# A change to a kernel

A Trainium2 kernel in Tile for eight cores. Each change is traced through the code before it is run; then its result is given, and at the end why.

## The inputs

From the reference program:

~~~python
kernel_name = 'mk_adaln_d1_jaxref_r4_f0587b'
~~~

The reference program's inputs, by name, type and shape, before any split over the cores:

~~~text
L0_attn_x: bfloat16 [4, 2048, 256]
L0_attn_Wq: bfloat16 [256, 256]
L0_attn_bq: bfloat16 [256]
L0_attn_Wk: bfloat16 [256, 256]
L0_attn_bk: bfloat16 [256]
L0_attn_Wv: bfloat16 [256, 256]
L0_attn_bv: bfloat16 [256]
L0_attn_Wo: bfloat16 [256, 256]
L0_attn_bo: bfloat16 [256]
L0_attn_rel_key: bfloat16 [512, 16]
L0_ffn_gate_w: bfloat16 [8, 256]
L0_ffn_gate_b: bfloat16 [8]
L0_ffn_w1: bfloat16 [8, 256, 256]
L0_ffn_b1: bfloat16 [8, 256]
L0_ffn_w2: bfloat16 [8, 256, 256]
L0_ffn_b2: bfloat16 [8, 256]
L0_ffn_w3: bfloat16 [8, 256, 256]
L0_ffn_b3: bfloat16 [8, 256]
L0_c: bfloat16 [4, 256]
L0_wmod: bfloat16 [256, 1536]
~~~

## The kernel

This version passes the check below.

~~~python
from collections import deque
import concourse.bass as bass
import concourse.tile as tile
from concourse import mybir
AF = mybir.ActivationFunctionType
ALU = mybir.AluOpType
BF = mybir.dt.bfloat16
F32 = mybir.dt.float32
U32 = mybir.dt.uint32
I32 = mybir.dt.int32
PSUM = bass.MemoryType.PSUM
NT = 8
EPS = 1e-5
BIG = 3.0e38
def input_shard_spec():
    b = ("core_a", "core_b")
    return {"L0_attn_x": (b, None, None), "L0_c": (b, None)}
def bc(ap, axis, n):
    a = ap.unsqueeze(axis)
    shape = list(a.shape)
    shape[axis] = n
    return a.to_broadcast(shape)
class Sub:
    def __init__(self, ap):
        self.ap = ap
    def __getitem__(self, idx):
        return self.ap if idx == slice(None) else self.ap[idx]
def kernel(tc, ins, outs):
    nc = tc.nc
    V, S, G, PE = nc.vector, nc.scalar, nc.gpsimd, nc.tensor
    x = ins["L0_attn_x"]
    out = outs[0]
    rho_sp = nc.sync.partition_id() % 2
    rho_pool = nc.gpsimd.partition_id() % 2
    rho_dve = nc.vector.partition_id() % 2
    from contextlib import ExitStack
    with ExitStack() as es:
        pool = lambda name, bufs, **k: es.enter_context(tc.tile_pool(name=name, bufs=bufs, **k))
        cst = pool("cst", 1)
        wk = pool("wk", 2)
        pn = pool("pn", 2)
        pf = pool("pf", 24)
        psS = pool("psS", 3, space=PSUM)
        psM = pool("psM", 2, space=PSUM)
        tail = [False]
        def ps(shape, dt=F32, name="m"):
            if tail[0] and name[:2] == "pl":
                a = psS.tile([128, 2, 4, 128], F32, name=name, tag="s")
                n = 1
                for d in shape[1:]:
                    n *= d
                v = a[:, 0].rearrange("p a b -> p (a b)")[:, 0:n]
                if len(shape) == 4:
                    v = v.rearrange("p (a b c) -> p a b c", a=shape[1], b=shape[2])
                return Sub(v)
            return psM.tile(shape, dt, name=name, tag="m")
        ev = [nc.dram_tensor(f"ev{t}", [128, 8, 256], BF) for t in range(NT)]
        qd = [nc.dram_tensor(f"qd{t}", [128, 256], BF) for t in range(NT)]
        cwd = [nc.dram_tensor(f"cwd{t}", [8, 128], BF) for t in range(NT)]
        es.enter_context(tc.manual_schedule(engines={PE.engine, S.engine, G.engine}))
        xn = {}
        def load_x(t):
            a = wk.tile([128, 2, 256], BF, name="xn", tag="xn", bufs=3)
            nc.sync.dma_start(out=a[:], in_=x[0, 256 * t:256 * t + 256, :].rearrange("(b p) f -> p b f", p=128))
            xn[t] = a
        def load(nm, shape, src, pl=cst, eng=nc.sync, **kw):
            a = pl.tile(shape, BF, name=nm, **kw)
            eng.dma_start(out=a[:], in_=src)
            return a
        spm = tc.manual_schedule(engines={nc.sync.engine, V.engine})
        spm.__enter__()
        load_x(0)
        cT = load("cT", [128, 2], ins["L0_c"][0, :].rearrange("(k p) -> p k", p=128), eng=nc.scalar)
        wm_src = ins["L0_wmod"][:, :].rearrange("(k p) o -> p k o", p=128)
        wmc = [load("wmod0", [128, 2, 512], wm_src[:, :, 0:512], pf, nc.scalar, tag="F")]
        rk = ins["L0_attn_rel_key"]
        rkt = load("rkt", [128, 4, 16], rk[:, :].rearrange("(b p) d -> p b d", p=128))
        wsrc = lambda nm: ins["L0_attn_" + nm][:, :].rearrange("(k p) o -> p k o", p=128)
        Wk = load("Wk", [128, 2, 256], wsrc("Wk"))
        Wq = load("Wq", [128, 2, 256], wsrc("Wq"), eng=nc.scalar)
        bqT = load("bqT", [128, 2], ins["L0_attn_bq"][:].rearrange("(j p) -> p j", p=128), eng=nc.scalar)
        load_x(1)
        Wv = load("Wv", [128, 2, 256], wsrc("Wv"))
        NB = 34
        def wmod(k, lo, n):
            assert lo % 512 + n <= 512
            return wmc[lo // 512][:, k, lo % 512:lo % 512 + n]
        L, W = {}, {}
        def bulk_loads():
            stk = L['stk'] = cst.tile([NB, 128], BF, name="stk")
            nc.sync.dma_start(out=stk[0:16, :], in_=ins["L0_ffn_b1"][:, :].rearrange("e (k p) -> (e k) p", p=128))
            nc.sync.dma_start(out=stk[16:32, :], in_=ins["L0_ffn_b2"][:, :].rearrange("e (k p) -> (e k) p", p=128))
            nc.sync.dma_start(out=stk[32:34, :], in_=ins["L0_attn_bv"][:].rearrange("(k p) -> k p", p=128))
            for i in (1, 2):
                wmc.append(load(f"wmod{i}", [128, 2, 512], wm_src[:, :, 512 * i:512 * i + 512], pf, tag="F"))
            Wo = L['Wo'] = load("Wo", [128, 2, 256], wsrc("Wo"))
            bo = L['bo'] = load("bo", [128, 256], ins["L0_attn_bo"][None, :].to_broadcast([128, 256]))
            xo = L['xo'] = cst.tile([128, NT, 256], BF, name="xo")
            nc.sync.dma_start(
                out=xo[:].unsqueeze(2),
                in_=x[0].rearrange("(t n two) f -> n t two f", two=2, t=NT)[:, :, bass.ds(rho_sp, 1), :])
            load_x(2)
            gw = L['gw'] = load("gw", [8, 256], ins["L0_ffn_gate_w"][:, :])
            gb8 = L['gb8'] = load("gb8", [128, 8], ins["L0_ffn_gate_b"][None, :].to_broadcast([128, 8]))
            for i in (1, 2, 3):
                W[i] = cst.tile([128, 8, 2, 256], BF, name=f"w{i}")
                for e in range(0, 8, 2):
                    nc.sync.dma_start(out=W[i][:, e:e + 2],
                                      in_=ins[f"L0_ffn_w{i}"][e:e + 2].rearrange("e (k p) o -> p e k o", p=128))
            b3 = L['b3'] = load("b3", [8, 256], ins["L0_ffn_b3"][:, :])
        idf = cst.tile([128, 128], F32, name="idf")
        V.memset(idf[:], 1.0)
        G.affine_select(out=idf[:], in_=idf[:], pattern=[[-1, 128]], compare_op=ALU.is_equal, fill=0.0,
                        base=0, channel_multiplier=1)
        idb = cst.tile([128, 128], BF, name="idb")
        G.tensor_copy(idb[:], idf[:])
        mhalf = cst.tile([128, 2], F32, name="mhalf")
        V.memset(mhalf[:], -0.5)
        idf1 = cst.tile([128, 1], F32, name="idf1")
        V.memset(idf1[:], 1.0)
        RTp = cst.tile([128, 832], BF, name="RTp")
        V.memset(RTp[:], 0.0)
        V.memset(RTp[:, bass.ds(160 + rho_dve, 1)], 0.0)
        sel8 = cst.tile([128, 8, 8, 16], BF, name="sel8")
        ii = cst.tile([128, 1], I32, name="ii")
        G.iota(ii[:], pattern=[[0, 1]], base=0, channel_multiplier=1)
        i4 = cst.tile([128, 16, 8], I32, name="i4")
        G.iota(i4[:], pattern=[[0, 16], [1, 8]], base=0, channel_multiplier=0)
        G.tensor_copy(sel8[:], bc(idb[:].rearrange("p (i d) -> p i d", d=16), 2, 8))
        def late_early():
            W0 = cst.tile([128, 130], F32, name="W0")
            G.memset(W0[:], 1.0)
            G.affine_select(out=W0[:], in_=W0[:], pattern=[[1, 130]], compare_op=ALU.is_ge, fill=0.0,
                            base=0, channel_multiplier=-1)
            G.tensor_copy(msk[:], W0[:, bass.ds(rho_pool, 64, 2)])
            for b0, b1 in ((0, 2), (2, 16)):
                G.memset(Vh[:, b0:b1, :, 16:17], 1.0)
                G.memset(Vh[:, b0:b1, 16, 0:16], 0.0)
            G.iota(iota8[:], pattern=[[1, 8]], base=0, channel_multiplier=0, allow_small_or_imprecise_dtypes=True)
        msk = cst.tile([128, 64], BF, name="msk")
        Kt = cst.tile([128, 2, 2048], BF, name="Kt")
        Vt = cst.tile([128, 16, 17 * 17], BF, name="Vt")
        Vh = Vt[:].rearrange("p b (h d) -> p b h d", d=17)
        iota8 = cst.tile([128, 8], F32, name="iota8")
        silb = cst.tile([128, 2], BF, name="silb")
        mA = cst.tile([128, 4], F32, name="mA")
        T = cst.tile([128, 768], BF, name="T")
        QZ, B8 = {}, {}
        def modmm(p, lo, n):
            for m in range(n):
                for k in range(2):
                    PE.matmul(p[:, m:m + 1], wmod(k, lo + 128 * m, 128), silb[:, k:k + 1],
                              start=(k == 0), stop=(k == 1))
        def ln(srcs, dst, t0=False):
            nb = len(srcs)
            mv = wk.tile([128, nb, 2], F32, name="mv", tag="mv", bufs=3)
            for b in range(nb):
                st = wk.tile([128, 6], F32, name="st", tag="st", bufs=4)
                V.bn_stats(st[:], srcs[b])
                V.bn_aggr(mv[:, b, :], st[:])
            ve = wk.tile([128, nb], F32, name="ve", tag="ve", bufs=3)
            rs = wk.tile([128, nb], F32, name="rs", tag="rs", bufs=3)
            G.tensor_scalar(ve[:], mv[:, :, 1], EPS, None, ALU.add)
            G.tensor_tensor(rs[:], ve[:], mhalf[:, 0:nb], ALU.pow)
            def fin():
                for b in range(nb):
                    V.tensor_scalar(dst[b], srcs[b], mv[:, b, 0:1], rs[:, b:b + 1], ALU.subtract, ALU.mult)
            return fin
        def make_qz(t, Q):
            QZ[t] = wk.tile([128, 2, 2, 128], BF, name="QZ", tag="QZ")
            for c in range(2):
                V.tensor_scalar(QZ[t][:, c], Q[:], par[:, c:c + 1], None, ALU.mult)
        def load_b8(t):
            B8[t] = wk.tile([128, 4, 2, 2, 128], BF, name="B8", tag="B8")
            for c in range(8):
                nc.sync.dma_start(out=B8[t][16 * c:16 * c + 16].rearrange("p r c j n -> p (r c) (j n)"),
                                  in_=qd[t][:, :].rearrange("(h d) x -> d h x", d=16))
        def mask_b8(t):
            v = B8[t][:].rearrange("p r c j n -> p (r c j) n")
            for i in range(2):
                V.tensor_tensor(v[:, 8 * i:8 * i + 8], v[:, 8 * i:8 * i + 8], bc(mask8[:], 1, 8), ALU.mult)
        def proj_tasks(t):
            st = {}
            early = t < 3
            def a():
                if t + 2 < NT and t > 0:
                    load_x(t + 2)
                xh = wk.tile([128, 2, 256], BF, name="xh", tag="xh")
                st["fin"] = ln([xn[t][:, b, :] for b in range(2)], [xh[:, b, :] for b in range(2)])
                st["xh"] = xh
            def a2():
                st["fin"]()
            def b():
                xh = st["xh"]
                p = ps([128, 2, 2, 128], BF, name="pxT")
                for k in range(2):
                    for b in range(2):
                        PE.transpose(p[:, k, b, :], xh[:, b, 128 * k:128 * k + 128], idb[:])
                hT = wk.tile([128, 2, 256], BF, name="hT", tag="hT")
                for k in range(2):
                    src = p[:, k].rearrange("p b n -> p (b n)")
                    if early and k == 1:
                        S.activation(hT[:, k, :], src, AF.Identity, bias=mA[:, k:k + 1], scale=mA[:, 2 + k:3 + k])
                    else:
                        V.tensor_scalar(hT[:, k, :], src, mA[:, 2 + k:3 + k], mA[:, k:k + 1], ALU.mult, ALU.add)
                hq = wk.tile([128, 2, 128], BF, name="hq", tag="hq")
                V.tensor_copy(hq[:], hT[:, :, bass.ds(rho_dve, 128, 2)])
                st["hT"], st["hq"] = hT, hq
            def kk():
                hT = st["hT"]
                p = ps([128, 2, 256], name="pK")
                for j in range(2):
                    for k in range(2):
                        PE.matmul(p[:, j, :], Wk[:, k, 128 * j:128 * j + 128], hT[:, k, :],
                                  start=(k == 0), stop=(k == 1))
                if early:
                    S.copy(Kt[:, :, 256 * t:256 * t + 256], p[:])
                else:
                    V.tensor_copy(Kt[:, :, 256 * t:256 * t + 256], p[:])
            def q():
                hq = st["hq"]
                p = ps([128, 2, 128], name="pQ")
                for j in range(2):
                    for k in range(2):
                        PE.matmul(p[:, j, :], Wq[:, k, 128 * j:128 * j + 128], hq[:, k, :], start=(k == 0), stop=(k == 1))
                Q = wk.tile([128, 2, 128], BF, name="Q", tag="Q")
                V.tensor_tensor(Q[:], p[:], bc(bqT[:], 2, 128), ALU.add)
                st["Q"] = Q
                make_qz(t, Q)
            def s8(r):
                def f():
                    if r == 0:
                        B8[t] = wk.tile([128, 4, 2, 2, 128], BF, name="B8", tag="B8")
                    p = ps([128, 2, 256], name="pS8")
                    for c in range(2):
                        PE.matmul(p[:, c, :], sel8[:, 2 * r + c].rearrange("p a d -> p (a d)"),
                                  st["Q"][:].rearrange("p j n -> p (j n)"), start=True, stop=True)
                    src = p[:].rearrange("p c (j n) -> p (c j) n", j=2)
                    dst = B8[t][:, r].rearrange("p c j n -> p (c j) n")
                    if r % 2 == t % 2:
                        S.copy(dst, src)
                        src = dst
                    V.tensor_tensor(dst, src, bc(mask8[:], 1, 4), ALU.mult)
                return f
            def s8d():
                nc.sync.dma_start(out=qd[t][:, :], in_=st["Q"][:].rearrange("p j n -> p (j n)"))
                load_b8(t)
            def s8m():
                mask_b8(t)
            def v():
                hT = st["hT"]
                p = ps([128, 2, 256], name="pV")
                for b in range(2):
                    for k in range(2):
                        PE.matmul(p[:, b, :], hT[:, k, 128 * b:128 * b + 128], Wv[:, k, :],
                                  start=(k == 0), stop=(k == 1))
                (S.copy if early else V.tensor_copy)(Vh[:, 2 * t:2 * t + 2, 0:16, 0:16], p[:].rearrange("p b (h d) -> p b h d", h=16))
            def qs():
                nc.sync.dma_start(out=qd[t][:, :], in_=st["Q"][:].rearrange("p j n -> p (j n)"))
            if t < 2:
                return [(a, 0.0), (a2, 0.0), (b, 0.3), (q, .3)], [(kk, .55), (s8(0), .27), (s8(1), .27), (v, .55), (s8(2), .27), (s8(3), .27), (qs, 0.)]
            return [(a, 0.0), (a2, 0.0), (b, 0.3), (q, .3), (s8d, 0.)], [(kk, .55), (v, .55), (s8m, 0.)]
        PN, PF = {}, {}
        deferred = []
        def steps(t):
            nn = min(5, 2 * t + 1)
            far = [("far", kb) for kb in range(2 * t - 4)]
            near = [("half", nn)] + [("near", d) for d in range(nn - 1, -1, -1)]
            return far + near if t < NT - 1 else far[:4] + near + far[4:]
        def scores(t, kind, i, rowmax=None, mxT=None):
            s = [psS.tile([128, 2, 4, 128], F32, name="s", tag="s") for _ in range(2)]
            if kind == "far":
                ops = [(i, slice(0, 128), slice(0, 128))]
            else:
                ops = [(2 * t + u - i, slice(64 * u, 64 * u + 64), slice(64 - 64 * u, 128 - 64 * u))
                       for u in ([1] if kind == "half" else [1, 0])]
            bias = kind == "near" or (kind == "half" and i <= 4)
            def rel(X):
                for a in range(8):
                    w0 = 640 - 16 * a - 128 * i
                    for r in (2 * X, 2 * X + 1):
                        o = s[X][:, r % 2].rearrange("p m (u n) -> p m u n", u=2)
                        b = B8[t][:, r].rearrange("p c j (u n) -> p (c j) u n", u=2)
                        if kind == "half":
                            o, b = o[:, :, 0], b[:, :, 1]
                        else:
                            b = b[:, :, ::-1]
                        PE.matmul(o[..., 8 * a:8 * a + 8], T[:, w0:w0 + 128], b[..., 8 * a:8 * a + 8],
                                  start=(X == 0 and a == 0), stop=(X == 1), skip_group_check=True)
            if bias:
                rel(0)
            for j in range(2):
                for kb, qs, os in ops:
                    for r in range(4):
                        PE.matmul(s[r // 2][:, r % 2].rearrange("p (c j) n -> p c j n", c=2)[:, :, j, os],
                                  Kt[32 * r:32 * r + 32, j, 128 * kb:128 * kb + 128],
                                  QZ[t][32 * r:32 * r + 32, :, j, qs],
                                  start=(j == 0 and kb == ops[0][0] and not (bias and r < 2)),
                                  stop=not (bias and r >= 2), tile_position=(32 * r, 0), skip_group_check=True)
            if bias:
                rel(1)
            safe = rowmax is not None or mxT is not None
            if mxT is not None:
                for r in range(4):
                    for m in range(4):
                        o = s[r // 2][:, r % 2, m]
                        w = mxT[:]
                        if kind == "half":
                            o, w = o[:, 0:64], w[:, 64:128]
                        elif kind == "near":
                            o = o.rearrange("p (u n) -> p u n", u=2)
                            w = w.rearrange("p (u n) -> p u n", u=2)[:, ::-1]
                        PE.matmul(o, D["nsel"][:, 4 * r + m:4 * r + m + 1].to_broadcast([32, 128]), w,
                                  start=False, stop=True, skip_group_check=True)
            if safe and kind == "near" and i == 0:
                for r in range(4):
                    v = s[r // 2][:, r % 2].rearrange("p m (u n) -> p (m u) n", u=2)
                    V.tensor_tensor(v, v, bc(D["negm"][:], 1, 8), ALU.add)
            if rowmax is not None:
                for r in range(4):
                    a, b = rowmax[r][:], s[r // 2][:, r % 2]
                    if kind == "half":
                        a, b = a[:, :, 64:128], b[:, :, 0:64]
                    elif kind == "near":
                        a = a.rearrange("p m (u n) -> p m u n", u=2)[:, :, ::-1]
                        b = b.rearrange("p m (u n) -> p m u n", u=2)
                    V.tensor_tensor(a, a, b, ALU.max)
                return
            for X in range(2):
                if kind == "far":
                    pt = pf.tile([128, 8, 128], BF, name="F", tag="F")
                    PF.setdefault((t, i), []).append(pt)
                    S.activation(pt[:].rearrange("p a n -> p (a n)"), s[X][:].rearrange("p r m n -> p (r m n)"),
                                 AF.Exp, scale=0.25)
                    continue
                if (t, X) not in PN:
                    PN[t, X] = pn.tile([128, 8, 6 * 128], BF, name="N", tag="N")
                dst = PN[t, X]
                src = s[X][:].rearrange("p r m n -> p (r m) n")
                if kind == "half":
                    S.activation(dst[:, :, 128 * i + 64:128 * i + 128], src[:, :, 0:64], AF.Exp, scale=0.25)
                else:
                    S.activation(dst[:, :, 128 * i + 64:128 * i + 192], src, AF.Exp, scale=0.25)
                    if i == 0 and not safe:
                        v = dst[:, :, 64:192].rearrange("p a (u n) -> p a u n", u=2)
                        deferred.append(lambda v=v: V.tensor_tensor(v, v, bc(bc(msk[:], 1, 2), 1, 8), ALU.mult))
        OT = {}
        def pv_mm(t, kbs, o, ms, first):
            top = 2 * t + 1
            for kb in kbs:
                qs = slice(64, 128) if kb == top else slice(0, 128)
                for m in ms:
                    for r in range(4):
                        h = 8 * (m % 2) + 2 * r + m // 2
                        if kb < 2 * t - 4:
                            mov = PF[t, kb][r // 2][:, 4 * (r % 2) + m, :]
                        else:
                            sl = 128 * (top - kb)
                            mov = PN[t, r // 2][:, 4 * (r % 2) + m, sl + qs.start:sl + 128]
                        PE.matmul(o[32 * r:32 * r + 32, m - ms[0], qs], Vt[:, kb, 17 * h:17 * h + 32], mov,
                                  start=(first and m == ms[0]), stop=True,
                                  tile_position=(0, 32 * r), skip_group_check=True)
                first = False
        def pv_chunk(t, kbs, st, first, last):
            def g():
                if first:
                    st["o"] = ps([128, 4, 128], name="pO")
                pv_mm(t, kbs, st["o"], [0, 1, 2, 3], first)
                if last:
                    OT[t] = wk.tile([128, 4, 128], BF, name="OT", tag="OT")
                    V.tensor_copy(OT[t][:, 0:2], st["o"][:, 0:2])
                    S.copy(OT[t][:, 2:4], st["o"][:, 2:4])
            return g, .22 + .27 * len(kbs)
        def pv_tasks(t):
            st = {}
            def f(m):
                def g():
                    if m == 0:
                        OT[t] = wk.tile([128, 4, 128], BF, name="OT", tag="OT")
                    st["o"] = ps([128, 1, 128], name="pO")
                    pv_mm(t, range(2 * t + 2), st["o"], [m], True)
                    V.tensor_copy(OT[t][:, m], st["o"][:, 0])
                return g, .22 + .066 * (2 * t + 2)
            return [f(m) for m in range(4)]
        D = {}
        def late_consts():
            def a():
                p = ps([128, NB], BF, name="pst")
                PE.transpose(p[:], stk[:], idb[0:NB, 0:NB])
                bT = cst.tile([128, NB], BF, name="bT")
                V.tensor_copy(bT[:], p[:])
                D["bT"] = bT
                p = ps([128, 4], name="pmB")
                modmm(p, 768, 4)
                mB = cst.tile([128, 4], F32, name="mB")
                V.tensor_copy(mB[:, 0:2], p[:, 0:2])
                V.tensor_scalar(mB[:, 2:4], p[:, 2:4], 1.0, None, ALU.add)
                D["mB"] = mB
            def gate(nm, lo):
                def f():
                    p = ps([128, 256], name="pg")
                    for k in range(2):
                        PE.matmul(p[:], silb[:, k:k + 1].to_broadcast([128, 128]), wmod(k, lo, 256),
                                  start=(k == 0), stop=(k == 1))
                    s = wk.tile([128, 256], F32, name="gs", tag="gs", bufs=1)
                    V.tensor_scalar(s[:], p[:], 0.0, None, ALU.is_ge)
                    g = cst.tile([128, 256], F32, name=nm)
                    V.scalar_tensor_tensor(g[:], p[:], 0.25, s[:], ALU.max, ALU.mult)
                    V.tensor_scalar(s[:], p[:], 0.0, None, ALU.is_lt)
                    a = wk.tile([128, 256], F32, name="gabs", tag="gabs", bufs=1)
                    V.scalar_tensor_tensor(a[:], p[:], -0.25, s[:], ALU.min, ALU.mult)
                    G.tensor_tensor(g[:], g[:], a[:], ALU.add)
                    D[nm] = g
                return f
            def b():
                bT = D["bT"]
                p = ps([128, 256], name="pbo")
                for k in range(2):
                    PE.matmul(p[:], bT[:, 32 + k:33 + k].to_broadcast([128, 128]), Wo[:, k, :],
                              start=(k == 0), stop=(k == 1))
                s = wk.tile([128, 256], F32, name="bos", tag="gs", bufs=1)
                V.tensor_tensor(s[:], p[:], bo[:], ALU.add)
                D["gbo"] = cst.tile([128, 256], F32, name="gbo")
                V.tensor_tensor(D["gbo"][:], s[:], D["ga"][:], ALU.mult)
                p = ps([128, 2, 8], BF, name="pgw")
                for k in range(2):
                    PE.transpose(p[:, k, :], gw[:, 128 * k:128 * k + 128], idb[0:8, 0:8])
                D["gwT"] = cst.tile([128, 2, 8], F32, name="gwT")
                V.tensor_copy(D["gwT"][:], p[:])
            return [(a, .6), (gate("ga", 512), .3), (b, .4), (gate("gb", 1280), .3)]
        def late_moe():
            def a():
                bT = D["bT"]
                nb1 = cst.tile([128, 8, 2], BF, name="nb1")
                V.tensor_scalar(nb1[:].rearrange("p e k -> p (e k)"), bT[:, 0:16], -1.0, None, ALU.mult)
                D["nb1"] = nb1
                p = ps([128, 8, 2], name="pb2")
                for e in range(8):
                    for m in range(2):
                        for k in range(2):
                            PE.matmul(p[:, e, m:m + 1], W[2][:, e, k, 128 * m:128 * m + 128],
                                      bT[:, 2 * e + k:2 * e + k + 1], start=(k == 0), stop=(k == 1))
                b2p = cst.tile([128, 8, 2], F32, name="b2p")
                V.tensor_tensor(b2p[:].rearrange("p e m -> p (e m)"), p[:].rearrange("p e m -> p (e m)"),
                                bT[:, 16:32], ALU.add)
                nb2 = cst.tile([128, 8, 2], F32, name="nb2")
                V.tensor_scalar(nb2[:], b2p[:], -1.0, None, ALU.mult)
                D["nb2"] = nb2
                ZB = cst.tile([128, 8, 2, 8], BF, name="ZB")
                G.memset(ZB[:], 0.0)
                for e in range(8):
                    G.tensor_copy(ZB[:, e, :, e], b2p[:, e, :])
                D["ZB"] = ZB
            def b():
                p = ps([8, 256], name="pb3")
                for e in range(8):
                    for k in range(2):
                        PE.matmul(p[:], D["ZB"][:, e, k, :], W[3][:, e, k, :],
                                  start=(e == 0 and k == 0), stop=(e == 7 and k == 1))
                b3p = cst.tile([8, 256], BF, name="b3p")
                V.tensor_tensor(b3p[:], p[:], b3[:], ALU.add)
                D["b3p"] = b3p
            return [(a, 1.8), (b, 1.7)]
        X2, H2, CWB, CWT = {}, {}, {}, {}
        def post_tasks(t):
            st = {}
            def a():
                p = ps([128, 2, 2, 4, 32], BF, name="pOt")
                for m in range(4):
                    PE.transpose(p[:, m // 2, m % 2].rearrange("p r c -> p (r c)"), OT[t][:, m, :], idb[:])
                rl = wk.tile([128, 2, 2, 4], F32, name="rl", tag="rl")
                V.reciprocal(rl[:].rearrange("p c j r -> p (c j) r"), p[:, :, :, :, 16].rearrange("p c j r -> p (c j) r"))
                at = wk.tile([128, 2, 4, 2, 16], BF, name="at", tag="at")
                for j in range(2):
                    V.tensor_tensor(at[:, j].rearrange("p r c d -> p c r d"), p[:, :, j, :, 0:16],
                                    bc(rl[:, :, j], 3, 16), ALU.mult)
                st["at"] = at
                if "okall" in D:
                    rlf = rl[:].rearrange("p c j r -> p (c j r)")
                    ok = wk.tile([128, 16], F32, name="ok", tag="ok")
                    G.tensor_scalar(ok[:], rlf, 1e-28, None, ALU.is_ge)
                    okh = wk.tile([128, 16], F32, name="okh", tag="okh")
                    G.tensor_scalar(okh[:], rlf, 1e28, None, ALU.is_le)
                    G.tensor_tensor(ok[:], ok[:], okh[:], ALU.mult)
                    G.tensor_tensor(D["okall"][:], D["okall"][:], ok[:], ALU.mult)
                xb = wk.tile([128, 256], F32, name="xb", tag="xb")
                G.tensor_tensor(xb[:], xo[:, t, :], D["gbo"][:], ALU.add)
                st["xb"] = xb
            def b():
                af = st["at"][:].rearrange("p j r c d -> p (j r c d)")
                p = ps([128, 2, 128], BF, name="paT")
                for k in range(2):
                    PE.transpose(p[:, k, :], af[:, 128 * k:128 * k + 128], idb[:])
                aT = wk.tile([128, 2, 128], BF, name="aT", tag="aT")
                V.tensor_copy(aT[:], p[:])
                st["aT"] = aT
            def c():
                p = ps([128, 256], name="pWo")
                for k in range(2):
                    PE.matmul(p[:], st["aT"][:, k, :], Wo[:, k, :], start=(k == 0), stop=(k == 1))
                tmp = wk.tile([128, 256], F32, name="tmp", tag="tmp", bufs=1)
                V.tensor_tensor(tmp[:], p[:], D["ga"][:], ALU.mult)
                X2[t] = wk.tile([128, 256], F32, name="x2", tag="x2", bufs=6)
                V.tensor_tensor(X2[t][:], tmp[:], st["xb"][:], ALU.add)
                xh = wk.tile([128, 256], F32, name="xh2", tag="xh2")
                st["fin"] = ln([X2[t][:]], [xh[:]])
                st["xh"] = xh
            def c2():
                st["fin"]()
            def d():
                p = ps([128, 2, 128], name="ph2")
                for k in range(2):
                    PE.transpose(p[:, k, :], st["xh"][:, 128 * k:128 * k + 128], idf[:])
                h32 = wk.tile([128, 2, 128], F32, name="h32", tag="h32")
                for k in range(2):
                    V.tensor_scalar(h32[:, k, :], p[:, k, :], D["mB"][:, 2 + k:3 + k], D["mB"][:, k:k + 1],
                                    ALU.mult, ALU.add)
                g0, n, _ = grp[t]
                if t == g0:
                    H2[g0] = wk.tile([128, 2, 256], BF, name="h2T", tag="h2T", bufs=3)
                G.tensor_copy(H2[g0][:, :, 128 * (t - g0):128 * (t - g0) + 128], h32[:])
                st["h32"] = h32
            def e():
                p = ps([128, 8], name="pgate")
                for k in range(2):
                    PE.matmul(p[:], st["h32"][:, k, :], D["gwT"][:, k, :], start=(k == 0), stop=(k == 1))
                lg = wk.tile([128, 8], F32, name="lg", tag="lg")
                V.tensor_tensor(lg[:], p[:], gb8[:], ALU.add)
                mx = wk.tile([128, 8], F32, name="mx", tag="mx")
                V.max(mx[:], lg[:])
                nm = wk.tile([128, 1], F32, name="nm", tag="nm")
                V.tensor_scalar(nm[:], mx[:, 0:1], -1.0, None, ALU.mult)
                ix = wk.tile([128, 8], U32, name="ix", tag="ix")
                V.max_index(ix[:], mx[:], lg[:])
                ixf = wk.tile([128, 2], F32, name="ixf", tag="ixf")
                V.tensor_copy(ixf[:], ix[:, 0:2])
                st.update(lg=lg, nm=nm, ixf=ixf)
            def e1():
                lg, nm, ixf = st["lg"], st["nm"], st["ixf"]
                ex = wk.tile([128, 8], F32, name="ex", tag="ex")
                sm = wk.tile([128, 1], F32, name="sm", tag="sm")
                S.activation(ex[:], lg[:], AF.Exp, bias=nm[:], accum_out=sm[:])
                st.update(ex=ex, sm=sm, ixf=ixf)
            def e2():
                ex, sm, ixf = st["ex"], st["sm"], st["ixf"]
                rc = wk.tile([128, 1], F32, name="rc", tag="rc")
                V.reciprocal(rc[:], sm[:])
                pr = wk.tile([128, 2], F32, name="pr", tag="pr")
                V.tensor_scalar(pr[:], ex[:, 0:2], rc[:], None, ALU.mult)
                c1 = wk.tile([128, 8], F32, name="c1", tag="c1")
                V.tensor_scalar(c1[:], iota8[:], ixf[:, 0:1], pr[:, 0:1], ALU.is_equal, ALU.mult)
                c2 = wk.tile([128, 8], F32, name="c2", tag="c2")
                V.tensor_scalar(c2[:], iota8[:], ixf[:, 1:2], pr[:, 1:2], ALU.is_equal, ALU.mult)
                cw = wk.tile([128, 8], BF, name="cw", tag="cw")
                V.tensor_tensor(cw[:], c1[:], c2[:], ALU.add)
                st["cw"] = cw
            def f():
                p = ps([8, 128], BF, name="pcw")
                PE.transpose(p[:], st["cw"][:], idb[:])
                CWT[t] = wk.tile([8, 128], BF, name="cwT", tag="cwT", bufs=8)
                V.tensor_copy(CWT[t][:], p[:])
                g0, n, _ = grp[t]
                if t == g0:
                    CWB[g0] = wk.tile([128, 8, 256], BF, name="cwb", tag="cwb", bufs=2)
                nc.sync.dma_start(out=cwd[t][:, :], in_=CWT[t][:])
                nc.sync.dma_start(out=CWB[g0][:, :, 128 * (t - g0):128 * (t - g0) + 128],
                                  in_=cwd[t][:, :].unsqueeze(0).to_broadcast([128, 8, 128]))
            def g():
                if grp[t][0] + grp[t][1] == t + 1:
                    moe.extend(moe_tasks(grp[t][0]))
            return [(a, .4), (b, .2), (c, .3), (c2, 0.), (d, .5), (e, .2), (e1, 0.), (e2, 0.), (f, .1), (g, 0.)]
        grp = {}
        for g0, n in ((0, 2), (2, 2), (4, 2), (6, 1), (7, 1)):
            for t in range(g0, g0 + n):
                grp[t] = (g0, n, 2 // n)
        def moe_tasks(t0):
            _, n, ne = grp[t0]
            nt = 128 * n
            h1, h2 = {}, {}
            def layer(i, e0, src):
                p = ps([128, ne, 2, nt], name=f"pl{i}")
                for ee in range(ne):
                    for m in range(2):
                        for k in range(2):
                            PE.matmul(p[:, ee, m, :], W[i][:, e0 + ee, k, 128 * m:128 * m + 128], src(ee, k),
                                      start=(k == 0), stop=(k == 1))
                return p[:].rearrange("p e m n -> p (e m) n")
            def relu(dst, p, nb, e0):
                V.tensor_tensor(dst[:].rearrange("p e m n -> p (e m) n"), p,
                                bc(nb[:, e0:e0 + ne, :].rearrange("p e m -> p (e m)"), 2, nt), ALU.max)
            def l1(e0):
                def f():
                    p = layer(1, e0, lambda ee, k: H2[t0][:, k, 0:nt])
                    h1[e0] = wk.tile([128, ne, 2, nt], BF, name="h1", tag="h1", bufs=4)
                    relu(h1[e0], p, D["nb1"], e0)
                return f
            def l2(e0):
                def f():
                    p = layer(2, e0, lambda ee, k: h1[e0][:, ee, k, :])
                    hh = wk.tile([128, ne, 2, nt], BF, name="hh", tag="hh", bufs=2)
                    relu(hh, p, D["nb2"], e0)
                    h2[e0] = wk.tile([128, ne, 2, nt], BF, name="h2", tag="h2", bufs=9)
                    G.tensor_tensor(h2[e0][:], hh[:], bc(CWB[t0][:, e0:e0 + ne, 0:nt], 2, 2), ALU.mult)
                return f
            st = {}
            def l3(t, part):
                ts = slice(128 * (t - t0), 128 * (t - t0) + 128)
                def f():
                    if part == 0:
                        st[t] = ps([128, 256], name="pl3")
                    p = st[t]
                    for e in range(4 * part, 4 * part + 4):
                        for k in range(2):
                            PE.matmul(p[:], h2[e // ne * ne][:, e % ne, k, ts], W[3][:, e, k, :],
                                      start=(e == 0 and k == 0), stop=False)
                    if part == 0:
                        return
                    PE.matmul(p[:], CWT[t][:], D["b3p"][:], start=False, stop=True)
                    y = wk.tile([128, 256], F32, name="y", tag="y", bufs=1)
                    V.tensor_tensor(y[:], p[:], D["gb"][:], ALU.mult)
                    mine = wk.tile([128, 256], BF, name="mine", tag="mine")
                    V.tensor_tensor(mine[:], y[:], X2[t][:], ALU.add)
                    st["mine", t] = mine
                return f
            def send(t):
                def f():
                    cc = cur[0]
                    inc = cc.remote_dma_broadcast_einops(ev[t][:, :, :], st["mine", t][:], remote_sem=cc.sems[t],
                                                         repeat="R p f -> S p R f")
                    cc.wait_inc(cc.sems[t], inc, acquire=[ev[t][:, :, :]])
                    nc.sync.dma_start(
                        out=out[:, 256 * t:256 * t + 256, :].rearrange("b (p r) f -> p b r f", r=2),
                        in_=ev[t][:, :, :].rearrange("p (b r) f -> p b r f", r=2))
                return f
            C = .46
            E = list(range(0, 8, ne))
            q = [(l1(E[0]), C), (l1(E[1]), C)]
            for i in range(2, len(E)):
                q += [(l1(E[i]), C), (l2(E[i - 2]), C)]
            q += [(l2(E[-2]), C), (l2(E[-1]), C)]
            for t in range(t0, t0 + n):
                q += [(l3(t, 0), .9), (l3(t, 1), .95), (send(t), 0.)]
            return q
        th = cst.tile([128, 2], F32, name="th")
        S.activation(th[:], cT[:], AF.Tanh, scale=0.5)
        sil = cst.tile([128, 2], F32, name="sil")
        pr0, pr1 = proj_tasks(0), proj_tasks(1)
        pr0, qr0 = pr0
        pr1, qr1 = pr1
        i2 = cst.tile([128, 1], I32, name="i2")
        V.tensor_scalar(i2[:], ii[:], 4, 1, ALU.logical_shift_right, ALU.bitwise_and)
        par = cst.tile([128, 2], F32, name="par")
        for c in range(2):
            V.tensor_scalar(par[:, c:c + 1], i2[:], c, None, ALU.is_equal)
        i3 = cst.tile([128, 1], I32, name="i3")
        V.tensor_scalar(i3[:], ii[:], 4, None, ALU.logical_shift_right)
        mask8 = cst.tile([128, 128], BF, name="mask8")
        V.tensor_tensor(mask8[:], i3[:].to_broadcast([128, 128]), i4[:].rearrange("p a b -> p (a b)"), ALU.is_equal)
        pr0[0][0]()
        NTd = wk.tile([128, 4, 8, 16], BF, name="NTd", tag="NTd", bufs=1)
        V.tensor_copy(NTd[:], bc(rkt[:], 2, 8))
        p = ps([128, 4, 128], BF, name="pT")
        for b in range(4):
            PE.transpose(p[:, b, :], NTd[:, b].rearrange("p a d -> p (a d)"), idb[:])
        R0c = cst.tile([128, 1], F32, name="R0c")
        V.tensor_copy(R0c[:], p[:, 0, 0:1])
        V.tensor_scalar(RTp[:, bass.ds(160 + rho_dve, 512)], p[:].rearrange("p b n -> p (b n)"), R0c[:], None,
                        ALU.subtract)
        for c in range(8):
            nc.sync.dma_start(out=T[16 * c:16 * c + 16, :], in_=RTp[16 * c:16 * c + 16, 31 - 2 * c:799 - 2 * c])
        V.tensor_scalar(sil[:], th[:], 1.0, 0.5, ALU.add, ALU.mult)
        V.tensor_tensor(silb[:], sil[:], cT[:], ALU.mult)
        p = ps([128, 4], name="pmA")
        modmm(p, 0, 4)
        V.tensor_copy(mA[:, 0:2], p[:, 0:2])
        V.tensor_scalar(mA[:, 2:4], p[:, 2:4], 1.0, None, ALU.add)
        pr0[1][0]()
        pr0[2][0]()
        pr0[3][0]()
        qr0[0][0]()
        for i in (1, 2, 4, 5):
            qr0[i][0]()
        bulk_loads()
        stk, Wo, bo, xo, gw, gb8, b3 = (L[n] for n in ('stk', 'Wo', 'bo', 'xo', 'gw', 'gb8', 'b3'))
        pr1[0][0]()
        pr1[1][0]()
        spm.__exit__(None, None, None)
        late_early()
        D["okall"] = cst.tile([128, 16], F32, name="okall")
        G.memset(D["okall"][:], 1.0)
        flags = cst.tile([128, 8, 16], BF, name="flags")
        evs = [ev[t][:, :, :] for t in range(NT)]
        ccx = tc.collective(replica_groups=[list(range(8))], shared_outs=evs + [flags[:]], sems=NT + 1)
        cur = [ccx.__enter__()]
        moe, pv, proj, proj2, late, chains = deque(), deque(), deque(), deque(), deque(), []
        proj.extend(pr1[2:])
        proj.append(qr0[3])
        proj.append(qr0[6])
        proj.extend(qr1)
        pend2 = []
        BUDGET = {"far": 1.85, "half": 1.7, "near": .85}
        lock = [False]
        used = [0.0]
        def run(q):
            f, c = q.popleft()
            f()
            used[0] += c
        def run_moe():
            run(moe)
            if moe and moe[0][1] == .95:
                run(moe)
        def run_posts():
            for ch in chains[:2]:
                if ch:
                    run(ch)
                while ch and ch[0][1] == 0. and len(ch) == 1:
                    run(ch)
            while chains and not chains[0]:
                chains.pop(0)
        def exact():
            tail[0] = False
            del D["okall"]
            PN.clear()
            PF.clear()
            ccx = tc.collective(replica_groups=[list(range(8))], shared_outs=evs, sems=NT)
            cur[0] = ccx.__enter__()
            negm = D["negm"] = wk.tile([128, 64], F32, name="negm", tag="negm", bufs=1)
            V.tensor_scalar(negm[:], msk[:], 1.0, BIG, ALU.subtract, ALU.mult)
            nsel = D["nsel"] = wk.tile([32, 16], BF, name="nsel", tag="nsel", bufs=1)
            V.tensor_tensor(nsel[:], idb[0:32, 0:16], idb[0:32, 16:32], ALU.add)
            V.tensor_scalar(nsel[:], nsel[:], -1.0, None, ALU.mult)
            for t in range(NT):
                Q = wk.tile([128, 2, 128], BF, name="Q", tag="Q")
                nc.sync.dma_start(out=Q[:].rearrange("p j n -> p (j n)"), in_=qd[t][:, :])
                make_qz(t, Q)
                load_b8(t)
                mask_b8(t)
                M = [pf.tile([128, 4, 128], F32, name="M", tag="F") for _ in range(4)]
                for r in range(4):
                    V.memset(M[r][:], -BIG)
                for kind, arg in steps(t):
                    scores(t, kind, arg, rowmax=M)
                mx = wk.tile([128, 16], F32, name="rmax", tag="rmax", bufs=1)
                for r in range(4):
                    p = ps([128, 4, 128], name="pM")
                    for m in range(4):
                        PE.transpose(p[:, m, :], M[r][:, m, :], idf[:])
                    V.tensor_reduce(mx[:, 4 * r:4 * r + 4], p[:], mybir.AxisListType.X, ALU.max)
                hl = wk.tile([128, 2, 16], BF, name="hl", tag="hl", bufs=1)
                V.tensor_copy(hl[:, 0], mx[:])
                V.tensor_tensor(hl[:, 1], mx[:], hl[:, 0], ALU.subtract)
                p = ps([32, 128], BF, name="pmT")
                PE.transpose(p[:], hl[:].rearrange("p a h -> p (a h)"), idb[:])
                mxT = wk.tile([32, 128], BF, name="mxT", tag="cwT", bufs=8)
                V.tensor_copy(mxT[:], p[:])
                for kind, arg in steps(t):
                    scores(t, kind, arg, mxT=mxT)
                for f, _ in pv_tasks(t) + post_tasks(t):
                    f()
                while moe:
                    run(moe)
            ccx.__exit__(None, None, None)
        last_avail, last_st, last_done = [], {}, [0]
        for t in range(NT):
            todo = steps(t)
            nfar = max(0, 2 * t - 4)
            if t > 0:
                pv.extend(pv_tasks(t - 1))
                proj2.extend(pend2)
                pend2 = []
                if t + 1 < NT:
                    a, b = proj_tasks(t + 1)
                    proj.extend(a)
                    if 2 < t + 1 < NT - 1:
                        pend2 = b
                    else:
                        proj.extend(b)
            if t == 2:
                late.extend(late_consts())
            if t == 3:
                late.extend(late_moe())
            for i, (kind, arg) in enumerate(todo):
                used[0] = 0.0
                if kind != "far":
                    if pv:
                        for f in deferred:
                            f()
                        deferred.clear()
                        while pv:
                            run(pv)
                        chains.append(deque(post_tasks(t - 1)))
                    while proj2 and t > 0:
                        run(proj2)
                used[0] = 0.0
                late_ops, deferred[:] = deferred[:], []
                scores(t, kind, arg)
                for f in late_ops:
                    f()
                left = len(todo) - i
                budget = BUDGET[kind]
                if proj2:
                    run(proj2)
                if pv and (i > 0 or nfar < 4):
                    run(pv)
                    while pv and len(pv) > nfar - 1 - i:
                        run(pv)
                    if not pv:
                        chains.append(deque(post_tasks(t - 1)))
                for _ in range(-(-len(proj) // left) if t or i else 0):
                    run(proj)
                if len(proj2) > 2:
                    run(proj2)
                if t == NT - 1 and left <= 4:
                    n = -(-len(last_avail) // left)
                    kbs, last_avail = last_avail[:n], last_avail[n:]
                    f, c = pv_chunk(t, kbs, last_st, last_done[0] == 0, False)
                    f()
                    used[0] += c
                    last_done[0] += 1
                if t == NT - 1:
                    top = 2 * t + 1
                    last_avail.extend({"far": [arg], "half": [], "near": [top - 1 - arg] + ([top] if arg == 0 else [])}[kind])
                if late:
                    run(late)
                if t >= 3 or t == 2 and not late:
                    run_posts()
                while moe and "b3p" in D and used[0] + .5 * moe[0][1] < budget and (t < NT - 1 or sum(c for _, c in moe) > 6):
                    run_moe()
            for q in (proj, late):
                while q:
                    run(q)
        for f in deferred:
            f()
        t = NT - 1
        pv_chunk(t, last_avail, last_st, last_done[0] == 0, True)[0]()
        last = deque(post_tasks(t))
        chains.append(last)
        tail[0] = True
        def send_flags():
            okb = wk.tile([128, 16], BF, name="okb", tag="okb", bufs=1)
            G.tensor_copy(okb[:], D["okall"][:])
            inc = cur[0].remote_dma_broadcast_einops(flags[:], okb[:], remote_sem=cur[0].sems[NT], repeat="R p f -> S p R f")
            cur[0].wait_inc(cur[0].sems[NT], inc, acquire=[flags[:]])
        last.insert(1, (send_flags, 0.))
        while chains or moe:
            run_posts()
            used[0] = 0.0
            while moe and used[0] < .9:
                run_moe()
        okm = wk.tile([128, 1], F32, name="okm", tag="okm", bufs=1)
        V.tensor_reduce(okm[:], flags[:], mybir.AxisListType.XY, ALU.min)
        p = ps([1, 1], name="pok")
        PE.matmul(p[:], okm[:], idf1[:], start=True, stop=True)
        bad = wk.tile([1, 1], I32, name="bad", tag="bad", bufs=1)
        V.tensor_scalar(bad[:], p[:], 127.5, None, ALU.is_lt)
        ccx.__exit__(None, None, None)
        rv = nc.values_load(bad[:], min_val=0, max_val=1)
        with tc.If(rv > 0):
            exact()
~~~

## The check

Each version is built for the chip and then run in the instruction-level simulator with its race detector on. The run must end, and the outputs must be finite and agree with the reference within bounds. A version can fail by a data race, a semaphore race, a deadlock, NaN or inf, wrong values, a read of memory that it has not written, or a refusal by the build. The simulator fills memory that was never written with NaN and refuses most reads of bytes that still belong to an earlier tile. Tile gives a tile its slot at its first write; tiles of one tag take their slots in the order in which the code first writes them, while other ready work may be reordered; a deadlock over slots is found when the kernel is built.

## Change 1, to the kernel above

~~~diff
--- before.py
+++ after.py
@@ -852,7 +852,7 @@
         p = ps([1, 1], name="pok")
         PE.matmul(p[:], okm[:], idf1[:], start=True, stop=True)
         bad = wk.tile([1, 1], I32, name="bad", tag="bad", bufs=1)
-        V.tensor_scalar(bad[:], p[:], 127.5, None, ALU.is_lt)
+        V.tensor_scalar(bad[:], p[:], 1000.0, None, ALU.is_lt)
         ccx.__exit__(None, None, None)
         rv = nc.values_load(bad[:], min_val=0, max_val=1)
         with tc.If(rv > 0):
~~~

### Trace

1. The single hunk alters the immediate in `V.tensor_scalar(bad[:], p[:], 127.5, None, ALU.is_lt)` to 1000.0. It touches `bad` ([1,1] I32, tag "bad") and reads the psM tile `pok`. No shape, tag, bank, semaphore or index changes.

2. The value in `p`. Each `ok` entry is a product of `is_ge` and `is_le` results, so 0 or 1. `okm` is a min over `flags`, at most 1. `PE.matmul(p[:], okm[:], idf1[:], start=True, stop=True)` sums 128 partitions, so p is at most 128. Before: 128 < 127.5 gives 0 on good data. Now 128 < 1000 always gives 1. The value stays inside `max_val=1`.

3. Consequence: `with tc.If(rv > 0): exact()` is taken on all eight cores. No core is left outside the second collective, so no peer waits alone. The body was already built in the passing version, because the If is a runtime branch; slots, space and operand legality are unchanged. What remains is whether `exact()` executes correctly.

4. Do the inputs of `exact()` survive? Kt, Vt, T, W, msk, mask8, par and idf live in `cst` under distinct names. `qd[t]` is written by `qs` for t = 0, 1 and by `s8d` for t = 2..7, so all eight are written before `nc.sync.dma_start(out=Q..., in_=qd[t][:, :])`. `load_b8` fills all 128 partitions in eight 16-row pieces, then `mask_b8` masks all 16 rows of v. Nothing is unwritten.

5. Pass one, t = 0: `steps` gives half 1, near 0. M is memset to -3e38. Half updates columns 64:128 from s columns 0:64; near reverses u on M, so M is in natural query order. At near 0, `negm` = (msk-1)*3e38 is 0 or -3e38; adding a score of modest size stays finite. Does a masked lane spoil the maximum? The transpose and `tensor_reduce` max see at least one allowed key per query, so no.

6. Pass two: `hl` holds high and low bf16 parts of mx, transposed to 32 rows, a*16+h. `nsel` column 4r+m has -1 at rows h and 16+h, so the matmul subtracts mx to about 16 bits. `w` uses 64:128 for half and reversed u for near, matching s. With `start=False` it adds to columns already written in that bank: far starts each bank at j = 0, and near starts banks of r < 2 by `rel(0)`. The Trainium skill's PSUM page says a matmul without first_mm adds where the bit is set, which holds here. Mask addition comes after the subtraction, then `AF.Exp` with scale 0.25 gives 0 at masked keys. The deferred multiply is skipped by `not safe`, properly, as the mask is already in.

7. Slots of tag F: M is 4*128*4 = 2048 bytes, equal to pt's 8*128*2. At t = 7 there are 4 M and 2*10 = 20 far tiles, 24 in all, equal to `bufs=24`. At t = 3, 4 + 4. The tiles of t = 6 are released by its `pv_tasks`, which precede t = 7 in code, so no cycle. Tag N holds two tiles per t in two slots, and t's reads end before t+1's first write. `mxT` in tag cwT needs 256 bytes as CWT does; a group holds at most two CWT plus the mxT, below 8.

8. Tail and MoE: `tail[0] = False` sends `pl` tiles to psM, [128,1,2,256] F32 = 2048 bytes, one bank. For t = 6, ne = 2, nt = 128: the same. `okall` is deleted, so post task a skips it. `g` extends moe at t = 1, 3, 5, 6, 7 and `while moe` drains it. X2 and H2 entries are rewritten before use.

9. Second use of `ev` and `out`: could a peer's second broadcast land in ev[t] while the first out DMA reads it? The first collective is closed by `ccx.__exit__` after all sends and flags, and `exact` enters a new one with its own `sems=NT`, declaring `shared_outs=evs`; the ready signals it owes its peers come after local readers of evs. `send` reads `cur[0]` at call time, so it uses the new semaphores. The collective's inner handshake is not printed. Both writes of `out` are local DMAs of Tile-tracked memory.

10. Values: softmax with its maximum subtracted equals the unshifted one up to rounding; the row sum is at least near 1, so `V.reciprocal` is finite. The second output overwrites the first with equally valid numbers.

11. Weighing: the change only forces the slow path, which recomputes everything. The riskiest access is the reuse of ev by remote writes, closed by `cur[0] = ccx.__enter__()` after the first exit. The residual doubt is that unprinted handshake. The forecast is a pass, at roughly double the work.

Verdict before the run: it passes the check (chance of passing: 84 in 100).

### Result

The version failed with a data race.

~~~text
concourse.bass_interp.WorkerRaceCondition: Worker process crashed during simulation: 1 (exit code 1), 2 (exit code 1), 3 (exit code 1), 4 (exit code 1), 5 (exit code 1), 6 (exit code 1), 7 (exit code 1), 8 (exit code 1)
Worker 1 raised bass_rust.PsumBankConflict: PSUM bank conflict (core 0): PE WRITE(s_6078) and the earlier PE WRITE(s_6078) both use PSUM bank 1, partitions 0-31, and nothing orders them: the earlier instruction is PE instruction #8073 and engine PE is only synchronized with PE instructions through #8029. PSUM collision: two Tensor Engine matmuls from different row tiles (stationary operands at SBUF partitions 32 and 0, tiling mode 32x128) write the same PSUM bank quadrant (partitions 0-127 and 0-127) without ordering. The PE array runs different row tiles of one tiling mode concurrently; on tr [cut]
Prior Instruction I-6101 :  PE Matmult out=[dt.float32@s_6078_set+640:[[1024, 128], [256, 2], [1, 64]]] in=[dt.bfloat16@QZ_5920_set+16576:[[512, 32], [256, 2], [1, 64]], dt.bfloat16@Kt_159_set+133120:[[4096, 32], [1, 128]]] start_tensor_calc=False stop_tensor_calc=True tile_size=(32, 128) tile_position=(32, 0) ldweights=False  layer=timed_kernel
Current Instruction I-6124 :  PE Matmult out=[dt.float32@s_6078_set+512:[[1024, 128], [1, 64]]] in=[dt.bfloat16@mxT_6076_set+64:[[128, 32], [1, 64]], dt.bfloat16@nsel_5915_set+4:[[16, 32], [0, 128]]] start_tensor_calc=False stop_tensor_calc=True tile_size=(32, 128) tile_position=(0, 0) ldweights=False  layer=timed_kernel
Prior Instruction Traceback:
File "kernel.py", line 859, in kernel
exact()
File "kernel.py", line 757, in exact
scores(t, kind, arg, mxT=mxT)
File "kernel.py", line 295, in scores
PE.matmul(s[r // 2][:, r % 2].rearrange("p (c j) n -> p c j n", c=2)[:, :, j, os],
C
~~~

## Trying a fix

The message names two PE writes to one `s` tile in PSUM bank 1: a Kt/QZ matmul at `tile_position=(32, 0)`, then the `nsel`/`mxT` matmul at (0, 0), both of tile size (32, 128). In `scores`, row tile 32r writes bank r % 2 of `s[r // 2]`. The maximum matmul has 32 contraction rows starting at partition 0 for every r, so for r = 1 row tile 0 enters row tile 32's bank; r = 2 and 3 repeat it. Queue order does not order row tiles of one mode. The 1000.0 threshold exposes this by running `exact()`. A repair needs a contraction over all 128 rows, the pattern `rel(1)` already uses after Kt matmuls. `idb` makes `nsel` rows from 32 up zero; `mxT` must be written and finite there too, for which zeros serve.

~~~diff
--- before.py
+++ after.py
@@ -311,5 +311,5 @@
                             o = o.rearrange("p (u n) -> p u n", u=2)
                             w = w.rearrange("p (u n) -> p u n", u=2)[:, ::-1]
-                        PE.matmul(o, D["nsel"][:, 4 * r + m:4 * r + m + 1].to_broadcast([32, 128]), w,
+                        PE.matmul(o, D["nsel"][:, 4 * r + m:4 * r + m + 1].to_broadcast([128, 128]), w,
                                   start=False, stop=True, skip_group_check=True)
             if safe and kind == "near" and i == 0:
@@ -727,6 +727,6 @@
             negm = D["negm"] = wk.tile([128, 64], F32, name="negm", tag="negm", bufs=1)
             V.tensor_scalar(negm[:], msk[:], 1.0, BIG, ALU.subtract, ALU.mult)
-            nsel = D["nsel"] = wk.tile([32, 16], BF, name="nsel", tag="nsel", bufs=1)
-            V.tensor_tensor(nsel[:], idb[0:32, 0:16], idb[0:32, 16:32], ALU.add)
+            nsel = D["nsel"] = wk.tile([128, 16], BF, name="nsel", tag="nsel", bufs=1)
+            V.tensor_tensor(nsel[:], idb[:, 0:16], idb[:, 16:32], ALU.add)
             V.tensor_scalar(nsel[:], nsel[:], -1.0, None, ALU.mult)
             for t in range(NT):
@@ -752,6 +752,7 @@
                 p = ps([32, 128], BF, name="pmT")
                 PE.transpose(p[:], hl[:].rearrange("p a h -> p (a h)"), idb[:])
-                mxT = wk.tile([32, 128], BF, name="mxT", tag="cwT", bufs=8)
-                V.tensor_copy(mxT[:], p[:])
+                mxT = wk.tile([128, 128], BF, name="mxT", tag="cwT", bufs=8)
+                V.memset(mxT[:], 0.0)
+                V.tensor_copy(mxT[0:32, :], p[:])
                 for kind, arg in steps(t):
                     scores(t, kind, arg, mxT=mxT)
~~~

The maximum matmul now uses the full array, so it no longer shares the 32x128 mode with the Kt matmuls; the passing kernel already mixes these two modes in one bank through `rel`. Rows 32 to 127 add zero products, so the values stay. `nsel` and `mxT` keep their bytes per partition, so the space total is unchanged. The risk is a second fault later in `exact()`, above all the reuse of `ev` by the second collective, which the first crash hid. Chance of passing: 75 in 100.

The patched version passed the check.

The run confirms that the full-array addition meets the check with `exact()` taken on all cores; the patched version was not run on a chip. It cures the fault and keeps the 1000.0 threshold, but gives up the 32-row operand. "A repair needs a contraction over all 128 rows" is too strong: copies of `nsel` and `mxT` at partitions 32r would keep each bank to its own row tile; that form was not run.

## Why change 1 failed

The deciding rule stands in the checker's message, and the Trainium skill's PSUM page states the same danger: matmuls from different row tiles of one tiling mode may not write one bank and quadrant unordered. Before the change, 128 < 127.5 gave 0, so the `If` kept these matmuls from running.

On a chip such an overlap raises error 1004 or gives wrong sums. Whether these two can overlap is unclear: the TensorE page says matmuls complete in program order, and 22 lie between. Not run on a chip.

The trace in hindsight. Step 6 went wrong. It counted the 32 rows of the `nsel` addition (a*16+h) and checked only the accumulate bits for its write to the bank. It never asked which row tile that operand occupies, nor what orders its write after the one from another row tile.

The printed code showed it: `Kt[32 * r:32 * r + 32, ...]` with `tile_position=(32 * r, 0)` sits beside a stationary operand that starts at partition 0, and `o = s[r // 2][:, r % 2, m]` is the same bank. The fast path escapes because each score bank has one row tile of that mode and `rel` uses all 128 rows of `T`.

Step 3 was right that the branch is now taken and that the earlier build left open whether `exact()` executes correctly. Step 11 then called the reuse of `ev` the riskiest access; the patched version passed with that reuse unchanged. Step 11 also says that the slow path recomputes everything, which is false: `exact()` reuses `Kt`, `Vt` and `qd`, as step 4 lists. Step 9 asserts when the ready signals come, which no printed line shows. Step 7 omits that the three `wmod` tiles also use tag F; they are older tiles, and no slot failure was reported.

To carry over. When a change makes an unexecuted branch run, list for every PSUM bank the start partition and row count of each matmul's stationary operand. Matmuls from different row tiles of one tiling mode that write one bank and quadrant need ordering, even on one engine's queue.
